# A change to a kernel

A Trainium2 kernel in Tile for eight cores. Each change is traced through the code before it is run; then its result is given, and at the end why.

## The inputs

From the reference program:

~~~python
kernel_name = 'mk_macaron_d1_jaxref_r4_ecf8da'
~~~

The reference program's inputs, by name, type and shape, before any split over the cores:

~~~text
L0_attn_x: bfloat16 [2, 1024, 512]
L0_attn_w_q: bfloat16 [512, 512]
L0_attn_w_k: bfloat16 [512, 512]
L0_attn_w_v: bfloat16 [512, 512]
L0_attn_w_o: bfloat16 [512, 512]
L0_ffn_weight: bfloat16 [512, 512]
L0_ffn_bias: bfloat16 [512]
L0_ffn_ln_gamma: bfloat16 [512]
L0_ffn_ln_beta: bfloat16 [512]
~~~

## The kernel

This version passes the check below.

~~~python
import numpy as np
import ml_dtypes
import concourse.bass as bass
from concourse.bass_isa import ReduceOp as RO
import concourse.tile as tile
from concourse import mybir
from concourse.libnrt import ArmIdentity
from concourse.kernels.custom_comms.operand import get_peer_info
BF = mybir.dt.bfloat16
F32 = mybir.dt.float32
I16 = mybir.dt.int16
I32 = mybir.dt.int32
AF = mybir.ActivationFunctionType
AL = mybir.AluOpType
AX = mybir.AxisListType
ET = mybir.EngineType
SHIFT = 35.0
L_LO = 1e-25
L_HI = 1e33
LN_EPS = 1e-5
EPS_LL = 1e-10 / (1.0 + 1e-5)
HALF_LL = 0.5 * (1.0 + 1e-5) ** -0.5
SLOT = (0, 2, 1, 3)
SCALE = float(1.0 / np.sqrt(32.0))
def input_shard_spec():
    heads = (("core_b", "hbm"), None)
    return {
        "L0_attn_x": ("core_a", None, None),
        "L0_attn_w_q": heads,
        "L0_attn_w_k": heads,
        "L0_attn_w_v": heads,
    }
def _constants():
    ident = np.eye(128, dtype=np.float32)
    rot = np.zeros((128, 128), np.float32)
    for p in range(128):
        if p % 32 < 16:
            rot[p + 16, p] = -1.0
        else:
            rot[p - 16, p] = 1.0
    t = np.arange(1024, dtype=np.float32)
    inv = (1.0 / 10000.0 ** (np.arange(0, 32, 2, dtype=np.float32) / np.float32(32))).astype(np.float32)
    fr = np.outer(t, inv)
    emb = np.concatenate([fr, fr], -1)
    cos = np.tile(np.cos(emb).T, (4, 1))
    sin = np.tile(np.sin(emb).T, (4, 1))
    bf = ml_dtypes.bfloat16
    return (
        np.concatenate([ident, rot], 1).astype(bf),
        np.concatenate([cos, sin], 1).astype(np.float32),
    )
_BY = {}
for _k in range(128):
    _a = ArmIdentity(_k, n=128)
    _BY[_a.logical] = _a
def _peer(arm, r):
    dst = _BY[arm.logical - arm.logical % 8 + r].pa
    return get_peer_info(arm.pa, dst)
def kernel(tc, ins, outs):
    nc = tc.nc
    ident_np, trig_np = _constants()
    cst_d = nc.inline_tensor(ident_np, name="cst_tab")
    trig_d = nc.inline_tensor(trig_np, name="trig_tab")
    x_d = ins["L0_attn_x"][0]
    out_d = outs[0]
    with (
        tc.sbuf_pool(name="cpool", bufs=1) as cp,
        tc.sbuf_pool(name="wpool", bufs=1) as wp,
        tc.sbuf_pool(name="stat", bufs=4) as sp,
        tc.sbuf_pool(name="work", bufs=3) as wk,
        tc.sbuf_pool(name="probs", bufs=4) as pb,
        tc.psum_pool(name="psum", bufs=2) as pp,
    ):
        gat = [cp.tile([128, 4, 4, 128], BF, name="gat0"), cp.tile([128, 2, 4, 4, 64], BF, name="gat1")]
        PW = [128, 64, 64]
        crecv = [cp.tile([128, 4, PW[p]], BF, name=f"crecv{p}") for p in range(3)]
        yrecv = [cp.tile([128, 4 if p else 8, 512], BF, name=f"yrecv{p}") for p in range(3)]
        frecv = cp.tile([1, 8, 16], F32, name="frecv")
        crecv_x = cp.tile([128, 4, 256], BF, name="crecv_x")
        yrecv_x = cp.tile([128, 8, 2, 512], BF, name="yrecv_x")
        pid = nc.sync.partition_id()
        with tc.collective(
            replica_groups=[list(range(8))],
            shared_outs=[b[:] for b in (*gat, *crecv, *yrecv, frecv, crecv_x, yrecv_x)],
            sems=14,
        ) as cc:
            g_sem, c_sem, y_sem = cc.sems[0:2], cc.sems[2:5], (cc.sems[5:7], cc.sems[7:9], cc.sems[9:11])
            f_sem, cx_sem, yx_sem, g2_sem, g3_sem = cc.sems[11], c_sem[0], y_sem[0], cc.sems[12], cc.sems[13]
            def group_send(jobs, with_flag=False):
                total, ftotal = {}, set()
                for arm in tc.SwitchCoreId([ET.Pool], n=128):
                    me = arm.logical % 8
                    g, j = me // 4 * 4, me % 4
                    order = (j ^ 2, j ^ 3, j ^ 1, j) if SLOT[j] < 2 else (j ^ 1, j, j ^ 2, j ^ 3)
                    for k, (dst_of, src_of, recvs) in enumerate(jobs):
                        for r in order:
                            info = _peer(arm, g + r)
                            sem = next(sem for sem, senders, _ in recvs if j in senders)
                            cc.remote_dma(
                                dst_of(j), src_of(r), remote_sem=sem,
                                pid=info.peer_pid, routing_id=info.peer_routing_id,
                                dma_engine_mask=info.peer_dma_mask,
                            )
                        for q, (_, senders, _) in enumerate(recvs):
                            inc = sum(
                                bin(_peer(_BY[arm.logical - me + g + x], me).peer_dma_mask).count("1") for x in senders
                            )
                            total.setdefault((k, q), set()).add(inc)
                    if with_flag:
                        finc = 0
                        for r in range(8):
                            info = _peer(arm, r)
                            cc.remote_dma(
                                frecv[:, me, :], flag[:], remote_sem=f_sem, pid=info.peer_pid,
                                routing_id=info.peer_routing_id, dma_engine_mask=info.peer_dma_mask,
                            )
                            finc += bin(_peer(_BY[arm.logical - me + r], me).peer_dma_mask).count("1")
                        ftotal.add(finc)
                for k, (_, _, recvs) in enumerate(jobs):
                    for q, (sem, _, bufs) in enumerate(recvs):
                        assert len(total[k, q]) == 1, total
                        cc.wait_inc(sem, total[k, q].pop(), acquire=bufs, expected_ns=2200)
                if with_flag:
                    assert len(ftotal) == 1, ftotal
                    cc.wait_inc(f_sem, ftotal.pop(), acquire=[frecv[:]], expected_ns=2200)
            region = tc.manual_schedule(engines={ET.PE, ET.Activation, ET.DVE, ET.Pool})
            region.__enter__()
            wf = wp.tile([128, 4, 512], BF, name="wf")
            wv_ = ins["L0_ffn_weight"].rearrange("(o p) f -> p o f", p=128)
            cst = cp.tile([128, 256], BF, name="cst")
            nc.scalar.dma_start(out=wf[:, 0:2, :], in_=wv_[:, 0:2, :])
            nc.scalar.dma_start(out=wf[:, 2:4, :], in_=wv_[:, 2:4, :])
            nc.scalar.dma_start(out=cst[:], in_=cst_d[:, :])
            nc.scalar.preload_act_table_set("natural_log_exp_and_others")
            xs = cp.tile([128, 2, 512], BF, name="xs")
            j = pid % 4
            nc.sync.dma_start(out=xs[:, 0, :], in_=x_d[bass.ds((j % 2) * 256 + (j // 2) * 128, 128), :])
            nc.sync.dma_start(out=xs[0:64, 1, :], in_=x_d[bass.ds(j * 64 + 512, 64), :])
            nc.sync.dma_start(out=xs[64:128, 1, :], in_=x_d[bass.ds(j * 64 + 768, 64), :])
            gb = cp.tile([8, 128], BF, name="gb")
            nc.sync.dma_start(out=gb[0:4, :], in_=ins["L0_ffn_ln_gamma"].rearrange("(a p) -> a p", p=128))
            nc.sync.dma_start(out=gb[4:8, :], in_=ins["L0_ffn_ln_beta"].rearrange("(a p) -> a p", p=128))
            brow0 = cp.tile([1, 512], BF, name="brow0")
            nc.sync.dma_start(out=brow0[:], in_=ins["L0_ffn_bias"].rearrange("(a p) -> a p", a=1))
            wqkv = wp.tile([128, 3, 512], BF, name="wqkv")
            for i, n in enumerate(("L0_attn_w_k", "L0_attn_w_q", "L0_attn_w_v")):
                nc.sync.dma_start(out=wqkv[:, i, :], in_=ins[n][:, :])
            trig = cp.tile([128, 2, 1024], F32, name="trig")
            tv = trig_d[:, :].rearrange("p (a t) -> p a t", a=2)
            wo = wp.tile([128, 4, 512], BF, name="wo")
            nc.sync.dma_start(out=trig[:, :, 0:512], in_=tv[:, :, 0:512])
            nc.sync.dma_start(out=wo[:], in_=ins["L0_attn_w_o"].rearrange("(o p) f -> p o f", p=128))
            nc.sync.dma_start(out=trig[:, :, 512:1024], in_=tv[:, :, 512:1024])
            ident = cst[:, 0:128]
            rot = cst[:, 128:256]
            ones_f = cp.tile([128, 128], F32, name="ones_f")
            nc.vector.memset(ones_f[:], 1.0)
            ones_b = cp.tile([128, 128], BF, name="ones_b")
            nc.vector.memset(ones_b[:], 1.0)
            warm = cp.tile([128, 512], BF, name="warm_rhs")
            nc.vector.memset(warm[:], 0.0)
            eps_ll = cp.tile([128, 1], F32, name="eps_ll")
            nc.vector.memset(eps_ll[:], EPS_LL)
            eps_ln = cp.tile([128, 1], F32, name="eps_ln")
            nc.vector.memset(eps_ln[:], LN_EPS)
            nshift = cp.tile([128, 1], F32, name="nshift")
            nc.vector.memset(nshift[:], -SHIFT)
            mrow = cp.tile([128, 2, 128], BF, name="mrow")
            nc.gpsimd.memset(mrow[:], 0.0)
            nc.gpsimd.memset(mrow[:, 0, 64:128], 1.0)
            nc.gpsimd.memset(mrow[:, 1, 0:64], -1.0e30)
            vaug = cp.tile([128, 8, 4, 33], BF, name="vaug")
            nc.gpsimd.memset(vaug[:, :, :, 32:33], 1.0)
            def moments(src):
                n = src.shape[0]
                st = sp.tile([n, 6], F32, name="st", tag=f"st{n}")
                mv = sp.tile([n, 2], F32, name="mv", tag=f"mv{n}")
                nc.vector.bn_stats(st[:], src)
                nc.vector.bn_aggr(mv[:], st[:])
                return mv
            def rstd(mv, eps):
                n = mv.shape[0]
                rs = sp.tile([n, 1], F32, name="rs", tag=f"rs{n}")
                lnv = sp.tile([n, 1], F32, name="lnv", tag=f"lnv{n}")
                nc.scalar.activation(lnv[:], mv[:, 1:2], AF.Ln, bias=eps[0:n])
                nc.scalar.activation(rs[:], lnv[:], AF.Exp, scale=-0.5)
                return rs
            def ln_stats(src, eps):
                mv = moments(src)
                return mv, rstd(mv, eps)
            def dummy(n, where=None):
                if where is None:
                    where = pp.tile([128, 512], F32, name="warm", tag="big")[:]
                for _ in range(n):
                    nc.tensor.matmul(where, ones_b[:], warm[:], start=True, stop=True)
            def normed(src, mv, rs, tag):
                n = src.shape[0]
                xn = wk.tile([n, 512], BF, name="xn", tag=f"{tag}{n}", bufs=2)
                nc.vector.tensor_scalar(
                    out=xn[:], in0=src, scalar1=mv[:, 0:1], scalar2=rs[:], op0=AL.subtract, op1=AL.mult
                )
                return xn
            def transposed(xn, tag="m"):
                n = xn.shape[0]
                ps = pp.tile([128, 4, n], BF, name="t_ps", tag=tag)
                for ft in range(4):
                    nc.tensor.transpose(ps[:, ft, :], xn[:, ft * 128 : ft * 128 + 128], ident[0:n, 0:n])
                return ps
            def parts(xn, split, tag="m"):
                n = xn.shape[0]
                out = []
                for a, b in ((0, split), (split, 4)):
                    ps = pp.tile([128, b - a, n], BF, name="t_ps", tag=tag)
                    for ft in range(a, b):
                        nc.tensor.transpose(ps[:, ft - a, :], xn[:, ft * 128 : ft * 128 + 128], ident[0:n, 0:n])
                    out.append(ps)
                return out
            def normed_parts(src, mv, rs, split, tag):
                n = src.shape[0]
                xn = wk.tile([n, 512], BF, name="xn", tag=f"{tag}{n}", bufs=2)
                for c in (slice(0, 128 * split), slice(128 * split, 512)):
                    nc.vector.tensor_scalar(
                        out=xn[:, c], in0=src[:, c], scalar1=mv[:, 0:1], scalar2=rs[:], op0=AL.subtract, op1=AL.mult
                    )
                return xn
            brow = cp.tile([1, 512], BF, name="brow")
            nc.gpsimd.tensor_scalar(out=brow[:], in0=brow0[:], scalar1=0.5, scalar2=None, op0=AL.mult)
            asum = cp.tile([128, 3], F32, name="asum")
            junk = [wk.tile([128, 1024], BF, name=f"junk{i}", tag=f"junk{i}", bufs=1) for i in range(2)]
            wt_ps = []
            def w_transposes(os_):
                for o in os_:
                    for ft in range(4):
                        nc.tensor.transpose(
                            wt_ps[ft // 2][:, ft % 2, o * 128 : o * 128 + 128],
                            wf[:, o, ft * 128 : ft * 128 + 128], ident,
                        )
            def xt_evac(xt_ps):
                xt = wk.tile([128, 4, 128], BF, name="xt", tag="xt", bufs=2)
                for ft in range(4):
                    nc.scalar.activation(
                        xt[:, ft, :], xt_ps[:, ft, :], AF.Identity, scale=gcol[:, ft : ft + 1],
                        bias=gcol[:, 4 + ft : 5 + ft],
                    )
                return xt
            def ffn1(t, xt):
                for ft in range(4):
                    nc.tensor.matmul(ys[t][:], xt[:, ft, :], wt[:, ft, :], start=False, stop=(ft == 3))
            wti = wp.tile([128, 4, 512], I16, name="wti")
            wt = wp.tile([128, 4, 512], BF, name="wt")
            wT = wp.tile([128, 3, 4, 128], BF, name="wT")
            wR = wp.tile([128, 2, 4, 128], BF, name="wR")
            x1 = cp.tile([128, 2, 512], BF, name="x1")
            xn2t = [cp.tile([128, 4, 128], BF, name="xn2t0"), cp.tile([128, 2, 4, 64], BF, name="xn2t1")]
            g_job = [
                (lambda s: gat[0][:, SLOT[s]], lambda r: xn2t[0][:],
                 [(g_sem[0], (0, 2), [gat[0][:, 0:2]]), (g2_sem, (1, 3), [gat[0][:, 2:4]])]),
                (lambda s: gat[1][:, 0, s], lambda r: xn2t[1][:, 0], [(g_sem[1], range(4), [gat[1][:, 0]])]),
                (lambda s: gat[1][:, 1, s], lambda r: xn2t[1][:, 1], [(g3_sem, range(4), [gat[1][:, 1]])]),
            ]
            def rotated(i):
                src = wT[:, i].rearrange("p f (h a k) -> p (f h) a k", a=2, k=16)
                dst = wR[:, i].rearrange("p f (h a k) -> p (f h) a k", a=2, k=16)
                nc.vector.tensor_scalar(
                    out=dst[:, :, 0, :], in0=src[:, :, 1, :], scalar1=-1.0, scalar2=None, op0=AL.mult
                )
                nc.vector.tensor_copy(dst[:, :, 1, :], src[:, :, 0, :])
            ys = [pp.tile([128, 512], F32, name="y", tag="o") for _ in range(2)]
            spare = ys[1][:]
            dummy(7, spare)
            wt_ps += [pp.tile([128, 2, 512], BF, name="wt_ps", tag="big") for _ in range(2)]
            nc.scalar.activation(
                junk[0][:], wf[:, 0:2, :].rearrange("p a f -> p (a f)"), AF.Abs, accum_out=asum[:, 0:1]
            )
            nc.scalar.activation(junk[1][:, 0:512], wf[:, 2, :], AF.Abs, accum_out=asum[:, 1:2])
            nc.vector.tensor_reduce(
                out=asum[:, 2:3], in_=wf[:, 3, :], axis=AX.X, op=AL.add, apply_absolute_value=True
            )
            w_transposes((0, 1))
            mv0, rs0 = ln_stats(xs[:, 0, :], eps_ll)
            tot = pp.tile([128, 4], F32, name="tot", tag="m")
            nc.tensor.matmul(tot[:, 0:3], ones_f[:], asum[:], start=True, stop=True)
            w_transposes((2, 3))
            winv = cp.tile([128, 3], F32, name="winv")
            nc.vector.tensor_reduce(out=winv[:, 2:3], in_=tot[:, 0:3], axis=AX.X, op=AL.add)
            nc.vector.tensor_scalar(
                out=winv[:, 0:1], in0=winv[:, 2:3], scalar1=float(1.0 / (512 * 512)), scalar2=1e-5,
                op0=AL.mult, op1=AL.add,
            )
            nc.vector.reciprocal(winv[:, 1:2], winv[:, 0:1])
            gb_ps = pp.tile([128, 8], BF, name="gb_ps", tag="m")
            nc.tensor.transpose(gb_ps[:], gb[:], cst[0:8, 0:8])
            nc.tensor.matmul(ys[0][:], ident, xs[:, 0, :], start=True, stop=False)
            gcol = cp.tile([128, 8], F32, name="gcol")
            nc.vector.tensor_scalar(out=gcol[:, 0:4], in0=gb_ps[:, 0:4], scalar1=HALF_LL, scalar2=None, op0=AL.mult)
            nc.vector.tensor_scalar(out=gcol[:, 4:8], in0=gb_ps[:, 4:8], scalar1=0.5, scalar2=None, op0=AL.mult)
            for ft in range(2, 4):
                nc.scalar.activation(wti[:, ft, :], wt_ps[1][:, ft % 2, :], AF.Copy, scale=winv[:, 1:2])
            xn = normed(xs[:, 0, :], mv0, rs0, "xn")
            for ft in range(2):
                nc.vector.tensor_scalar(
                    out=wti[:, ft, :], in0=wt_ps[0][:, ft, :], scalar1=winv[:, 1:2], scalar2=None, op0=AL.mult,
                )
            dummy(1, spare)
            xt_ps = parts(xn, 2)
            dummy(4, spare)
            nc.tensor.matmul(ys[0][:], ones_b[0:1, :], brow[:], start=False, stop=False)
            def clip(ft):
                nc.vector.tensor_scalar(
                    out=wt[:, ft, :], in0=wti[:, ft, :], scalar1=-1.0, scalar2=1.0, op0=AL.max, op1=AL.min
                )
            xt = wk.tile([128, 4, 128], BF, name="xt", tag="xt", bufs=2)
            for ft in range(2):
                nc.scalar.activation(
                    xt[:, ft, :], xt_ps[0][:, ft, :], AF.Identity, scale=gcol[:, ft : ft + 1],
                    bias=gcol[:, 4 + ft : 5 + ft],
                )
            clip(0)
            clip(1)
            for ft in range(2, 4):
                nc.vector.tensor_scalar(
                    out=xt[:, ft, :], in0=xt_ps[1][:, ft - 2, :], scalar1=gcol[:, ft : ft + 1],
                    scalar2=gcol[:, 4 + ft : 5 + ft], op0=AL.mult, op1=AL.add,
                )
            clip(2)
            clip(3)
            dummy(1, spare)
            for ft in range(4):
                nc.tensor.matmul(ys[0][:], xt[:, ft, :], wt[:, ft, :], start=False, stop=(ft == 3))
            woT = wp.tile([128, 4, 512], BF, name="woT")
            woC = wp.tile([128, 4, 512], BF, name="woC")
            x1C = cp.tile([128, 512], BF, name="x1C")
            wtg = wp.tile([128, 4, 512], BF, name="wtg")
            bcol = cp.tile([128, 4, 128], BF, name="bcol")
            nc.gpsimd.tensor_copy(
                bcol[:], gcol[:, 4:8].rearrange("p (a b) -> p a b", b=1).to_broadcast([128, 4, 128])
            )
            zb = cp.tile([128, 512], F32, name="zb")
            zb2 = cp.tile([128, 256], F32, name="zb2")
            cmb = cp.tile([128, 4], BF, name="cmb")
            x1m = cp.tile([128, 1], BF, name="x1m")
            def prep_wo(half):
                w_ps = pp.tile([128, 2, 512], BF, name="wo_ps", tag="m")
                for o in range(4):
                    for f in range(2):
                        ft = 2 * half + f
                        nc.tensor.transpose(
                            w_ps[:, f, o * 128 : o * 128 + 128], wo[:, o, ft * 128 : ft * 128 + 128], ident
                        )
                return half, w_ps
            def evac_wo(state):
                half, w_ps = state
                nc.vector.tensor_copy(woT[:, 2 * half : 2 * half + 2, :], w_ps[:])
            def mean_wo():
                cm_ps = pp.tile([128, 4], F32, name="cm_ps", tag="m")
                for ft in range(4):
                    for o in range(4):
                        nc.tensor.matmul(
                            cm_ps[:, ft : ft + 1], wo[:, o, ft * 128 : ft * 128 + 128], ones_b[:, 0:1],
                            start=(o == 0), stop=(o == 3),
                        )
                cm = sp.tile([128, 4], F32, name="cm")
                nc.vector.tensor_scalar(out=cm[:], in0=cm_ps[:], scalar1=1.0 / 512, scalar2=None, op0=AL.mult)
                nc.gpsimd.tensor_copy(cmb[:], cm[:])
                return cm
            def prep_bias():
                nc.tensor.matmul(ys[1][:], ones_b[0:1, :], brow[:], start=True, stop=False)
                for ft in range(4):
                    nc.tensor.matmul(ys[1][:], bcol[:, ft, :], wt[:, ft, :], start=False, stop=(ft == 3))
            prep_bias()
            mv1 = moments(xs[:, 1, :])
            rs1 = rstd(mv1, eps_ll)
            mv2 = moments(ys[0][:])
            xn = normed(xs[:, 1, :], mv1, rs1, "xn")
            rs2 = rstd(mv2, eps_ln)
            xn2 = normed_parts(ys[0][:], mv2, rs2, 3, "xn2")
            xt_ps = transposed(xn, "big")
            w_ps = pp.tile([128, 4, 4, 128], BF, name="w_ps", tag="big")
            for i in range(3):
                for ft in range(4):
                    nc.tensor.transpose(w_ps[:, i, ft, :], wqkv[:, i, ft * 128 : ft * 128 + 128], ident)
            xt = wk.tile([128, 4, 128], BF, name="xt", tag="xt", bufs=2)
            def xt_part(fts):
                for ft in fts:
                    nc.scalar.activation(
                        xt[:, ft, :], xt_ps[:, ft, :], AF.Identity, scale=gcol[:, ft : ft + 1],
                        bias=gcol[:, 4 + ft : 5 + ft],
                    )
            nc.scalar.copy(zb[:], ys[1][:])
            xt_part((0, 1))
            xt2_ps = parts(xn2, 3)
            nc.scalar.copy(xn2t[0][:, 0:3, :], xt2_ps[0][:])
            xt_part((2, 3))
            nc.vector.tensor_copy(xn2t[0][:, 3:4, :], xt2_ps[1][:])
            def prep_weight(fts):
                for ft in fts:
                    nc.gpsimd.tensor_scalar(
                        out=wtg[:, ft, :], in0=wt[:, ft, :], scalar1=gcol[:, ft : ft + 1], scalar2=None, op0=AL.mult
                    )
            prep_weight((0, 1, 2))
            group_send(g_job[0:1])
            nc.tensor.matmul(ys[1][:], ident, xs[:, 1, :], start=True, stop=False)
            nc.tensor.matmul(ys[1][:], ones_b[0:1, :], brow[:], start=False, stop=False)
            w0 = prep_wo(0)
            ffn1(1, xt)
            nc.vector.tensor_copy(wT[:, 0], w_ps[:, 0])
            rotated(0)
            nc.vector.tensor_copy(wT[:, 1], w_ps[:, 1])
            nc.scalar.copy(wT[:, 2], w_ps[:, 2])
            nc.scalar.copy(x1[:, 0, :], ys[0][:])
            def centre_wo(cm):
                for ft in range(4):
                    nc.vector.tensor_scalar(
                        out=woC[:, ft, :], in0=woT[:, ft, :], scalar1=cm[:, ft : ft + 1], scalar2=None,
                        op0=AL.subtract,
                    )
            def centre_x1():
                mv = moments(x1[:, 1, :])
                nc.vector.tensor_scalar(
                    out=x1C[:], in0=x1[:, 1, :], scalar1=mv[:, 0:1], scalar2=None, op0=AL.subtract
                )
                nc.vector.tensor_copy(x1m[:], mv[:, 0:1])
            rotated(1)
            evac_wo(w0)
            mv3 = moments(ys[1][:])
            rs3 = rstd(mv3, eps_ln)
            nmr = sp.tile([128, 1], F32, name="nmr")
            nc.vector.tensor_scalar(
                out=nmr[:], in0=mv3[:, 0:1], scalar1=rs3[:], scalar2=-1.0, op0=AL.mult, op1=AL.mult
            )
            xn2b = wk.tile([128, 512], BF, name="xn", tag="xn2128", bufs=2)
            nc.scalar.activation(xn2b[:], ys[1][:], AF.Identity, scale=rs3[:], bias=nmr[:])
            def send_tile1():
                xt2_ps = transposed(xn2b, "o")
                for k in range(2):
                    nc.scalar.copy(xn2t[1][:, k], xt2_ps[:, :, 64 * k : 64 * k + 64])
                nc.vector.tensor_copy(x1[:, 1, :], ys[1][:])
                group_send(g_job[1:3])
            qk = [cp.tile([128, 1024], BF, name="kT"), cp.tile([128, 1024], BF, name="qT")]
            kT, qT = qk
            pend = {}
            def proj(which, g):
                ps = pp.tile([128, 2, 256], F32, name="pj", tag="m" if g else "big")
                for a, w in enumerate((wT,) if g else (wT, wR)):
                    for ft in range(4):
                        if g < 2:
                            tok = gat[0][:, 2 * g : 2 * g + 2, ft, :]
                        else:
                            tok = gat[1][:, g - 2, :, ft, :]
                        nc.tensor.matmul(ps[:, a, :], w[:, which, ft, :], tok, start=(ft == 0), stop=(ft == 3))
                if g:
                    sb = wk.tile([128, 256], BF, name="pj_sb", tag="pj_sb")
                    if g == 1:
                        nc.scalar.copy(sb[:], ps[:, 0, :])
                    else:
                        nc.vector.tensor_copy(sb[:], ps[:, 0, :])
                    pend[which, g] = (ps, sb)
                else:
                    pend[which, g] = (ps, None)
            def rope(which, g):
                ps, sb = pend.pop((which, g))
                cs = slice(256 * g, 256 * g + 256)
                if sb is not None:
                    nc.tensor.matmul(ps[:, 1, :], rot, sb[:], start=True, stop=True)
                tmp = wk.tile([128, 2, 256], F32, name="tmp", tag="tmp")
                nc.vector.tensor_tensor(out=tmp[:], in0=ps[:, 0:2, :], in1=trig[:, :, cs], op=AL.mult)
                eng = nc.gpsimd if which == 0 else nc.vector
                eng.tensor_tensor(out=qk[which][:, cs], in0=tmp[:, 0, :], in1=tmp[:, 1, :], op=AL.add)
            def vproj(g, n=2):
                ps = pp.tile([128, 4, 128], F32, name="vps", tag="o" if g < 2 else "m")
                for k in range(n):
                    for ft in range(4):
                        if g < 2:
                            nc.tensor.matmul(
                                ps[:, k, :], gat[0][:, 2 * g + k, ft, :], wT[:, 2, ft, :],
                                start=(ft == 0), stop=(ft == 3),
                            )
                            continue
                        for b in range(2):
                            nc.tensor.matmul(
                                ps[64 * b : 64 * b + 64, k, :],
                                gat[1][:, g - 2, 2 * k + b, ft, :],
                                wT[:, 2, ft, :], start=(ft == 0), stop=(ft == 3),
                            )
                for k in range(0, n, 2):
                    nc.vector.tensor_copy(
                        vaug[:, 2 * g + k : 2 * g + k + 2, :, 0:32],
                        ps[:, k : k + 2, :].rearrange("p k (h d) -> p k h d", h=4),
                    )
            PIECES = [[(0, 1), (2, 3)], [(4, 5)], [(6, 7)]]
            ctxT = [cp.tile([128, 256 * len(g)], BF, name=f"ctxT{p}") for p, g in enumerate(PIECES)]
            CHUNKS = {
                (0, 1): [[0, 1]], (2, 3): [[0, 1], [2, 3]], (4, 5): [[0, 1], [2, 3], [4, 5]],
                (6, 7): [[0, 1], [2, 3], [4, 5], [6, 7]],
            }
            UNITS = [(grp, kts, pair) for grp in CHUNKS for kts in CHUNKS[grp] for pair in range(2)]
            o_tiles = {}
            probs = {}
            def scores(i):
                grp, kts, pair = UNITS[i]
                s_ps = pp.tile([128, 2, 512], F32, name="s_ps", tag="big")
                segs = []
                col = 0
                for kt in kts:
                    qs = [q for q in grp if q >= kt]
                    n = 128 * len(qs)
                    for hh in range(2):
                        h = 2 * pair + hh
                        hp = slice(32 * h, 32 * h + 32)
                        kc = kT[hp, kt * 128 : kt * 128 + 128]
                        c0, q0 = col, qs[0] * 128
                        if kt in grp:
                            nc.tensor.matmul(
                                s_ps[:, hh, col : col + 128], mrow[hp.start : hp.start + 1, 0, :],
                                mrow[hp.start : hp.start + 1, 1, :], start=True, stop=False,
                            )
                            nc.tensor.matmul(
                                s_ps[:, hh, col : col + 128], kc, qT[hp, q0 : q0 + 128], start=False, stop=True
                            )
                            c0, q0 = c0 + 128, q0 + 128
                        if c0 < col + n:
                            nc.tensor.matmul(
                                s_ps[:, hh, c0 : col + n], kc, qT[hp, q0 : (qs[-1] + 1) * 128], start=True, stop=True
                            )
                    for q in qs:
                        segs.append((kt, q, col))
                        col += 128
                pt = pb.tile([128, 2, 512], BF, name="pt", tag="pt")
                nc.scalar.activation(pt[:, :, 0:col], s_ps[:, :, 0:col], AF.Exp, bias=nshift[:], scale=SCALE)
                probs[i] = (pt, segs)
            def open_bank(grp):
                if grp not in o_tiles:
                    bank = pp.tile([128, 512], F32, name="o_ps", tag="o")
                    o_tiles[grp] = [bank[:, 0:264].rearrange("p (a h d) -> p a h d", a=2, h=4), 0, bank]
            def weigh(i):
                grp, kts, pair = UNITS[i]
                open_bank(grp)
                o_ps = o_tiles[grp][0]
                total = 4 * sum(q + 1 for q in grp)
                pt, segs = probs.pop(i)
                for kt, q, c0 in segs:
                    for hh in range(2):
                        h = 2 * pair + hh
                        k = o_tiles[grp][1]
                        nc.tensor.matmul(
                            o_ps[:, grp.index(q), h, :], pt[:, hh, c0 : c0 + 128], vaug[:, kt, h, :],
                            start=(k == 0), stop=(k == total - 1),
                        )
                        o_tiles[grp][1] += 1
            def keep_warm(grp, n):
                open_bank(grp)
                for _ in range(n):
                    nc.tensor.matmul(
                        o_tiles[grp][2][:, 264:512], ones_b[:], warm[:, 0:248], start=o_tiles[grp][1] == 0,
                        stop=o_tiles[grp][1] == 0,
                    )
            def to_ctx(cq, dst):
                n = cq.shape[1]
                c_ps = pp.tile([128, n, 128], BF, name="c_ps", tag="m")
                for i in range(n):
                    nc.tensor.transpose(c_ps[:, i, :], cq[:, i, :], ident)
                nc.vector.tensor_copy(dst.rearrange("p (n t) -> p n t", n=n), c_ps[:])
            eq = cp.tile([128, 4, 8], BF, name="eq")
            flag = cp.tile([1, 16], F32, name="flag")
            def normalise(k):
                grp = (2 * k, 2 * k + 1)
                o_ps = o_tiles[grp][0]
                ls = o_ps[:, :, :, 32:33]
                rl = sp.tile([128, 2, 4, 1], F32, name="rl", tag="rl")
                nc.vector.reciprocal(rl[:], ls)
                cq = wk.tile([128, 2, 4, 32], BF, name="cq", tag="cq")
                nc.vector.tensor_tensor(
                    out=cq[:], in0=o_ps[:, :, :, 0:32], in1=rl[:].to_broadcast([128, 2, 4, 32]), op=AL.mult
                )
                pend["n", k], pend["l", k] = cq, rl
            def check_sums(k):
                rl = pend.pop(("l", k))
                lc = sp.tile([128, 2, 4, 1], F32, name="lc", tag="lc")
                nc.vector.tensor_scalar(
                    out=lc[:], in0=rl[:], scalar1=1.0 / L_LO, scalar2=1.0 / L_HI, op0=AL.min, op1=AL.max
                )
                nc.vector.tensor_tensor(
                    out=eq[:, k].rearrange("p (a b c) -> p a b c", a=2, c=1), in0=lc[:], in1=rl[:], op=AL.is_equal
                )
            def context(k):
                cq = pend.pop(("n", k))
                p = max(k - 1, 0)
                to_ctx(
                    cq[:].rearrange("p a h d -> p a (h d)"),
                    ctxT[p][:, 256 * (k % 2) : 256 * (k % 2) + 256] if p == 0 else ctxT[p][:],
                )
            def exact():
                ctx_x = cp.tile([128, 4, 256], BF, name="ctx_x")
                vd = cp.tile([128, 8, 128], BF, name="vd")
                nc.gpsimd.tensor_copy(vd[:].rearrange("p k (h d) -> p k h d", h=4), vaug[:, :, :, 0:32])
                for q in range(8):
                    qm = wk.tile([128, 4, 128], BF, name="qm", tag="qm", bufs=2)
                    nc.gpsimd.memset(qm[:], 0.0)
                    for h in range(4):
                        hp = slice(32 * h, 32 * h + 32)
                        nc.gpsimd.tensor_copy(qm[hp, h, :], qT[hp, 128 * q : 128 * q + 128])
                    sc = wk.tile([128, 8, 512], F32, name="sc", tag="sc", bufs=1)
                    pt = wk.tile([128, 8, 512], BF, name="ptx", tag="ptx", bufs=1)
                    top = wk.tile([128, 512], F32, name="top", tag="top", bufs=1)
                    for kt in range(q + 1):
                        st = pp.tile([128, 4, 128], F32, name="sT", tag="big")
                        nc.tensor.matmul(st[:], kT[:, 128 * kt : 128 * kt + 128], qm[:], start=True, stop=True)
                        nc.scalar.copy(sc[:, kt, :], st[:].rearrange("p h t -> p (h t)"))
                        if kt == q:
                            nc.vector.memset(
                                sc[64:128, kt, :].rearrange("p (h t) -> p h t", h=4)[:, :, 0:64], -1.0e30
                            )
                        if kt == 1:
                            nc.vector.tensor_tensor(out=top[:], in0=sc[:, 0, :], in1=sc[:, 1, :], op=AL.max)
                        elif kt:
                            nc.vector.tensor_tensor(out=top[:], in0=top[:], in1=sc[:, kt, :], op=AL.max)
                    mx = wk.tile([128, 512], F32, name="mx", tag="mx", bufs=1)
                    nc.gpsimd.partition_all_reduce(mx[:], top[:] if q else sc[:, 0, :], 128, RO.max)
                    c2 = pp.tile([128, 4, 128], F32, name="c2", tag="m")
                    ls = wk.tile([128, 512], F32, name="ls", tag="ls", bufs=1)
                    for kt in range(q + 1):
                        nc.vector.tensor_tensor(out=sc[:, kt, :], in0=sc[:, kt, :], in1=mx[:], op=AL.subtract)
                        nc.scalar.activation(pt[:, kt, :], sc[:, kt, :], AF.Exp, scale=SCALE)
                        nc.tensor.matmul(
                            c2[:].rearrange("p h t -> p (h t)"), vd[:, kt, :], pt[:, kt, :],
                            start=(kt == 0), stop=(kt == q),
                        )
                        if kt == 0:
                            nc.vector.tensor_copy(ls[:], pt[:, 0, :])
                        else:
                            nc.vector.tensor_tensor(out=ls[:], in0=ls[:], in1=pt[:, kt, :], op=AL.add)
                    l2 = wk.tile([128, 4, 128], F32, name="l2", tag="l2", bufs=1)
                    nc.gpsimd.partition_all_reduce(l2[:].rearrange("p h t -> p (h t)"), ls[:], 128, RO.add)
                    r2 = wk.tile([128, 4, 128], F32, name="r2", tag="r2", bufs=1)
                    nc.vector.reciprocal(r2[:], l2[:])
                    for h in range(4):
                        hp = slice(32 * h, 32 * h + 32)
                        if q < 4:
                            to, shape = ctx_x[hp, SLOT[q], 0:128], lambda a: a
                        else:
                            r, col = 2 * (q % 2), 128 + 64 * (q // 2 - 2)
                            to, shape = ctx_x[hp, r : r + 2, col : col + 64], lambda a: a.rearrange("p (a t) -> p a t", a=2)
                        nc.vector.tensor_tensor(out=to, in0=shape(c2[hp, h, :]), in1=shape(r2[hp, h, :]), op=AL.mult)
                return ctx_x
            def piece_job(p):
                w = PW[p]
                def mine(r):
                    r = r if p else SLOT[r]
                    return ctxT[p][:, r * w : r * w + w]
                return (lambda s: crecv[p][:, s, :], mine, [(c_sem[p], range(4), [crecv[p][:]])])
            def project(cr, t, part, o=None):
                if part == 0:
                    o = pp.tile([128, 512], F32, name="op", tag="o")
                    nc.tensor.matmul(o[:], ident, x1[:, t, :], start=True, stop=False)
                for s in ((0, 1), (2, 3))[part]:
                    nc.tensor.matmul(o[:], cr[:, s, :], woT[:, s, :], start=False, stop=(s == 3))
                return o
            def tail_moments(o):
                mv = moments(o[:])
                return o, mv
            def tail_scale(state):
                o, mv = state
                return o, mv, rstd(mv, eps_ll)
            def tail_norm(state):
                o, mv, rs = state
                return o, normed(o[:], mv, rs, "xn")
            def tail_res(state):
                x2z = wk.tile([128, 512], F32, name="x2z", tag="x2z", bufs=2)
                nc.vector.tensor_tensor(out=x2z[:], in0=state[0][:], in1=zb[:], op=AL.add)
                return x2z
            def tail_in(state):
                o, xn = state
                xt_ps = transposed(xn)
                xt = wk.tile([128, 4, 128], BF, name="xt", tag="xt", bufs=2)
                nc.vector.tensor_copy(xt[:], xt_ps[:])
                return pp.tile([128, 512], F32, name="y2", tag="o"), xt
            def tail_mm(state, fts):
                y, xt = state
                for ft in fts:
                    nc.tensor.matmul(y[:], xt[:, ft, :], wtg[:, ft, :], start=(ft == 0), stop=(ft == 3))
            def tail_out(state, x2z):
                y, xt = state
                yo = wk.tile([128, 512], BF, name="yo", tag="yo128", bufs=2)
                for c in (slice(0, 256), slice(256, 512)):
                    nc.vector.tensor_tensor(out=yo[:, c], in0=y[:, c], in1=x2z[:, c], op=AL.add)
                return yo
            def split_bias():
                nc.gpsimd.tensor_copy(zb2[0:64, :], zb[0:64, 0:256])
                nc.gpsimd.tensor_copy(zb2[64:128, :], zb[64:128, 256:512])
            def project_of(p, part, o=None):
                return project(crecv[p], 0, part, o)
            def residual_T(p, hf):
                ps = pp.tile([128, 2, 512], F32, name="x_ps", tag="big")
                for f in range(2):
                    cs = slice(128 * (2 * hf + f), 128 * (2 * hf + f) + 128)
                    nc.tensor.matmul(
                        ps[:, 0, 64 * f : 64 * f + 64], x1C[:, cs], cst[:, 64 * (p - 1) : 64 * p],
                        start=(f == 0), stop=False,
                    )
                return ps
            def project_T(p, hf, ps=None):
                ps = residual_T(p, hf) if ps is None else ps
                for f in range(2):
                    cs = slice(128 * (2 * hf + f), 128 * (2 * hf + f) + 128)
                    for r in range(4):
                        nc.tensor.matmul(
                            ps[:, 0, 64 * f : 64 * f + 64], woC[:, r, cs], crecv[p][:, r, :],
                            start=False, stop=(f == 1 and r == 3),
                        )
                return ps
            def centred(x_ps, both):
                xT = wk.tile([128, 4, 64], BF, name="xT", tag="xT", bufs=2)
                sq = wk.tile([128, 4, 64], BF, name="sq", tag="sq", bufs=2)
                for k in range(2):
                    h = slice(2 * k, 2 * k + 2)
                    src = x_ps[k][:, 0, 0:128].rearrange("p (a b) -> p a b", a=2)
                    if both or k:
                        nc.scalar.copy(xT[:, h, :], src)
                        nc.scalar.activation(sq[:, h, :], src, AF.Square)
                    else:
                        nc.vector.tensor_copy(xT[:, h, :], src)
                        nc.vector.tensor_tensor(out=sq[:, h, :], in0=xT[:, h, :], in1=xT[:, h, :], op=AL.mult)
                return xT, sq
            HV = (slice(0, 64), slice(64, 128))
            def means(p):
                m_ps = pp.tile([128, 1], F32, name="m_ps", tag="o")
                for hv in HV:
                    nc.tensor.matmul(m_ps[hv], cst[:, 64 * (p - 1) : 64 * p], x1m[:], start=True, stop=False)
                for r in range(4):
                    for hv in HV:
                        nc.tensor.matmul(m_ps[hv], crecv[p][:, r, :], cmb[:, r : r + 1], start=False, stop=(r == 3))
                mean = sp.tile([128, 1], F32, name="mean", tag="mean64")
                nc.scalar.copy(mean[:], m_ps[:])
                return mean
            def residual(xT):
                o = pp.tile([128, 256], F32, name="op", tag="m")
                for f in range(2):
                    for k, hv in enumerate(HV):
                        nc.tensor.matmul(
                            o[hv, 128 * f : 128 * f + 128], xT[:, 2 * k + f, :], ident, start=True, stop=True
                        )
                return o
            def row_scale(sq, x_ps):
                v_ps = x_ps[0][:, 1, 0:1]
                for ft in range(4):
                    for hv in HV:
                        nc.tensor.matmul(v_ps[hv], sq[:, ft, :], ones_b[:, 0:1], start=(ft == 0), stop=(ft == 3))
                lnv = sp.tile([128, 1], F32, name="lnv", tag="lnv64")
                rs = sp.tile([128, 1], F32, name="rs", tag="rs64")
                nc.scalar.activation(lnv[:], v_ps, AF.Ln, scale=1.0 / 512, bias=eps_ll[:])
                nc.scalar.activation(rs[:], lnv[:], AF.Exp, scale=-0.5)
                return rs
            def ffn2(xT, rs, o, mean):
                z = wk.tile([128, 256], F32, name="z", tag="z", bufs=2)
                nc.vector.scalar_tensor_tensor(
                    out=z[:], in0=o[:], scalar=mean[:], in1=zb2[:], op0=AL.add, op1=AL.add
                )
                yo = wk.tile([128, 256], BF, name="yo", tag="yo64", bufs=2)
                y = pp.tile([128, 256], F32, name="y2", tag="o")
                for ft in range(4):
                    for k, hv in enumerate(HV):
                        nc.tensor.matmul(
                            y[hv, :], xT[:, ft, :], wtg[:, ft, 256 * k : 256 * k + 256], start=(ft == 0), stop=(ft == 3)
                        )
                nc.vector.scalar_tensor_tensor(out=yo[:], in0=y[:], scalar=rs[:], in1=z[:], op0=AL.mult, op1=AL.add)
                return yo
            def send_out(p, yo):
                for arm in tc.SwitchCoreId([ET.Pool] if p else [ET.Pool, ET.SP], n=128):
                    me = arm.logical % 8
                    info = _peer(arm, 0)
                    if p == 0 and me == 0:
                        nc.sync.dma_start(out=out_d[0, 0 : PW[0], :], in_=yo[:])
                        continue
                    slot = me if p else me // 4 * 4 + SLOT[me % 4]
                    for h, hv in enumerate(HV):
                        cs = slice(256 * h, 256 * h + 256)
                        if p:
                            dst, src = yrecv[p][HV[slot % 2], slot // 2, cs], yo[hv, :]
                        else:
                            dst, src = yrecv[p][:, slot, cs], yo[:, cs]
                        cc.remote_dma(
                            dst, src, remote_sem=y_sem[p][me // 4], pid=info.peer_pid,
                            routing_id=info.peer_routing_id, dma_engine_mask=info.peer_dma_mask,
                        )
            def store_out(p, batches=(0, 1), part=None):
                t0 = (0, 512, 768)[p]
                n = 2 if p else 4
                for arm in tc.SwitchCoreId([ET.Pool, ET.SP], n=128):
                    if arm.logical % 8:
                        continue
                    for b in batches:
                        lo = 0 if p else 1 - b
                        inc = sum(
                            bin(_peer(_BY[arm.logical + 4 * b + r], 0).peer_dma_mask).count("1")
                            for r in range(lo, 4)
                        )
                        inc *= 2
                        got = yrecv[p][:, n * b + lo : n * b + n, :]
                        if part != 1:
                            cc.wait_inc(y_sem[p][b], inc, acquire=[got])
                        g0, g1 = (lo, n) if part is None else (lo, lo + 1) if part == 0 else (lo + 1, n)
                        dst = out_d[b, t0 + 128 * g0 : t0 + 128 * g1, :]
                        nc.sync.dma_start(
                            out=dst.rearrange("(j p) f -> p j f", p=128), in_=yrecv[p][:, n * b + g0 : n * b + g1, :]
                        )
            H = {}
            fill = {
                0: lambda: (proj(1, 2), proj(0, 2), prep_weight((3,)), split_bias()),
                1: lambda: (rope(1, 2), rope(0, 2)),
                2: lambda: (H.update(w=prep_wo(1)), normalise(0), check_sums(0), evac_wo(H["w"])),
                3: lambda: vproj(2),
                4: lambda: context(0),
                5: lambda: (normalise(1), proj(1, 3)),
                6: lambda: (check_sums(1), rope(1, 3)),
                7: lambda: proj(0, 3),
                8: lambda: (rope(0, 3), H.update(a=project_of(0, 0))),
                9: lambda: (
                    project_of(0, 1, H["a"]), H.update(a=tail_moments(H["a"])), H.update(x=tail_res(H["a"])),
                ),
                10: lambda: H.update(a=tail_scale(H["a"])),
                11: lambda: (normalise(2), vproj(3), H.update(a=tail_norm(H["a"]))),
                12: lambda: (context(2), group_send([piece_job(1)]), H.update(cm=mean_wo())),
                14: lambda: (
                    tail_mm(H["a"], (2, 3)), centre_x1(), send_out(0, tail_out(H["a"], H["x"])), centre_wo(H["cm"]),
                ),
                16: lambda: keep_warm((6, 7), 1),
                17: lambda: keep_warm((6, 7), 2),
            }
            mid = {
                6: lambda: (context(1), group_send([piece_job(0)])),
                13: lambda: H.update(a=tail_in(H["a"])),
                14: lambda: tail_mm(H["a"], (0, 1)),
            }
            proj(0, 0)
            proj(1, 0)
            rope(0, 0)
            rope(1, 0)
            proj(0, 1)
            proj(1, 1)
            send_tile1()
            scores(0)
            rope(1, 1)
            scores(1)
            rope(0, 1)
            vproj(0, 4)
            scores(2)
            for i in range(len(UNITS)):
                if i + 3 < len(UNITS):
                    scores(i + 3)
                mid.get(i, lambda: None)()
                weigh(i)
                fill.get(i, lambda: None)()
            normalise(3)
            xpB = [project_T(1, hf) for hf in range(2)]
            xB, sqB = centred(xpB, True)
            store_out(0, (0,), 0)
            context(3)
            group_send([piece_job(2)])
            mB = means(1)
            store_out(0, (0,), 1)
            gate = cp.tile([1, 16], BF, name="gate")
            nc.sync.dma_start(out=gate[:], in_=ctxT[2][0:1, 0:16])
            store_out(0, (1,))
            check_sums(2)
            oB = residual(xB)
            rsB = row_scale(sqB, xpB)
            yB = ffn2(xB, rsB, oB, mB)
            xrC = [residual_T(2, hf) for hf in range(2)]
            send_out(1, yB)
            store_out(1, (1, 0))
            check_sums(3)
            x_ps = [project_T(2, hf, xr) for hf, xr in enumerate(xrC)]
            xC, sqC = centred(x_ps, False)
            mC = means(2)
            oC = residual(xC)
            rsC = row_scale(sqC, x_ps)
            yC = ffn2(xC, rsC, oC, mC)
            cnt = pp.tile([1, 32], F32, name="cnt", tag="o")
            nc.tensor.matmul(cnt[:], ones_b[:, 0:1], eq[:].rearrange("p a b -> p (a b)"), start=True, stop=True)
            bad = sp.tile([1, 1], F32, name="bad")
            nc.vector.tensor_reduce(out=bad[:], in_=cnt[:], axis=AX.X, op=AL.add)
            nc.vector.tensor_scalar(
                out=flag[:], in0=bad[:].to_broadcast([1, 16]), scalar1=4095.5, scalar2=None, op0=AL.is_lt
            )
            send_out(2, yC)
            cc.remote_dma_broadcast_einops(frecv[:], flag[:], remote_sem=f_sem, repeat="R p f -> S p R f")
            cc.wait_inc(f_sem, 16, acquire=[frecv[:]], expected_ns=2200)
            anybad = sp.tile([1, 1], F32, name="anybad")
            nc.vector.tensor_reduce(
                out=anybad[:], in_=frecv[:].rearrange("p a b -> p (a b)"), axis=AX.X, op=AL.add
            )
            flag_i = sp.tile([1, 1], I32, name="flag_i")
            nc.vector.tensor_copy(flag_i[:], anybad[:])
            store_out(2)
            v = nc.values_load(flag_i[:])
            with tc.If(v > 0):
                ctx_x = exact()
                group_send([(lambda s: crecv_x[:, s, :], lambda r: ctx_x[:, r, :], [(cx_sem, range(4), [crecv_x[:]])])])
                y_x = cp.tile([128, 2, 512], BF, name="y_x")
                for t in range(2):
                    cr = crecv_x[:, :, 128 * t : 128 * t + 128]
                    o = project(cr, t, 0)
                    project(cr, t, 1, o)
                    st = tail_in(tail_norm(tail_scale(tail_moments(o))))
                    x2z = tail_res((o,))
                    tail_mm(st, range(4))
                    yt = tail_out(st, x2z)
                    nc.vector.tensor_copy(y_x[:, t, :], yt[:])
                for arm in tc.SwitchCoreId([ET.Pool, ET.SP], n=128):
                    me = arm.logical % 8
                    info = _peer(arm, 0)
                    cc.remote_dma(
                        yrecv_x[:, me], y_x[:], remote_sem=yx_sem[me // 4], pid=info.peer_pid,
                        routing_id=info.peer_routing_id, dma_engine_mask=info.peer_dma_mask,
                    )
                    if me == 0:
                        for b in range(2):
                            inc = sum(
                                bin(_peer(_BY[arm.logical + 4 * b + r], 0).peer_dma_mask).count("1")
                                for r in range(4)
                            )
                            got = yrecv_x[:, 4 * b : 4 * b + 4]
                            cc.wait_inc(yx_sem[b], inc, acquire=[got])
                            for r in range(4):
                                t0 = 128 * SLOT[r]
                                nc.sync.dma_start(out=out_d[b, t0 : t0 + 128, :], in_=got[:, r, 0, :])
                            for t0, rows in ((512, 0), (768, 64)):
                                nc.sync.dma_start(
                                    out=out_d[b, t0 : t0 + 256, :].rearrange("(j p) f -> p j f", p=64),
                                    in_=got[rows : rows + 64, :, 1, :],
                                )
            region.__exit__(None, None, None)
~~~

## The check

Each version is built for the chip and then run in the instruction-level simulator with its race detector on. The run must end, and the outputs must be finite and agree with the reference within bounds. A version can fail by a data race, a semaphore race, a deadlock, NaN or inf, wrong values, a read of memory that it has not written, or a refusal by the build. The simulator fills memory that was never written with NaN and refuses most reads of bytes that still belong to an earlier tile. Tile gives a tile its slot at its first write; tiles of one tag take their slots in the order in which the code first writes them, while other ready work may be reordered; a deadlock over slots is found when the kernel is built.

## Change 1, to the kernel above

~~~diff
--- before.py
+++ after.py
@@ -880,7 +880,7 @@
             bad = sp.tile([1, 1], F32, name="bad")
             nc.vector.tensor_reduce(out=bad[:], in_=cnt[:], axis=AX.X, op=AL.add)
             nc.vector.tensor_scalar(
-                out=flag[:], in0=bad[:].to_broadcast([1, 16]), scalar1=4095.5, scalar2=None, op0=AL.is_lt
+                out=flag[:], in0=bad[:].to_broadcast([1, 16]), scalar1=5000.0, scalar2=None, op0=AL.is_lt
             )
             send_out(2, yC)
             cc.remote_dma_broadcast_einops(frecv[:], flag[:], remote_sem=f_sem, repeat="R p f -> S p R f")
~~~

### Trace

1. The diff has one hunk. In the write of `flag[:]` ([1,16] F32), the `AL.is_lt` immediate goes from 4095.5 to 5000.0. Shapes, tags, banks and semaphores stay as they were. The value goes on through `frecv`, `anybad`, `flag_i` and `v` to `tc.If(v > 0)`.

2. Which value results? `eq` is [128,4,8] of `is_equal` results, each 0 or 1. `cnt` sums over partitions and `bad` over 32 columns, so at most 128·32 = 4096. 4096 < 5000 is always true, so every flag is 1.0. `frecv` holds 8·16 ones, `anybad` = 128, `flag_i` = 128, and all cores enter the If. The branch is now the last writer of all output rows and must be traced as live code.

3. Does `exact()` compute the right attention? For q=0, kt=0: `qm` holds each head's 32 rows in its own column block and zeros elsewhere, so `kT.T @ qm` gives keys × (head, query). The memset masks keys 64..127 against queries 0..63 when `kt == q`, which is the block that `mrow` masks in the main path. `top` is not written for q=0, but the reduce takes `top[:] if q else sc[:, 0, :]`. For q=1, `kt == 1` writes it first, after the mask. At q=7, `sc` and `ptx` fill slots 0..7. Softmax subtracts `mx`, so `l2` is positive and finite. No unwritten read or NaN arises.

4. PSUM: `sT` is 512 F32 columns, one bank, in tag "big". `c2` is one bank in "m", accumulated from `start=(kt == 0)` to `stop=(kt == q)`. The Trainium skill's PSUM page says `first_mm` clears only its own bank, so the `sT` starts leave `c2`'s bits alone. The final multiply reads one PSUM input (`c2`) and one SBUF input (`r2`), which is legal.

5. Is the layout right per destination? q<4 goes to `ctx_x[hp, SLOT[q], 0:128]`: q=1 goes to core 2, whose `x_d` start is 0·256+1·128 = 128. q=4 goes to cores 0 and 1, columns 128..191; q=7 to cores 2 and 3, columns 192..255. These match `j*64+512` and `j*64+768`. All 4·256 columns get written.

6. The exchange: each core s writes `crecv_x[:, s, :]` on four peers, and the wait covers `range(4)`, acquiring the whole buffer. `project` uses `cr[:, s, :]` with `woT[:, s, :]`; halves 0 and 1 were evacuated by `evac_wo` earlier. `wtg` 0..2 come from the first `prep_weight` and 3 from fill 0. `x1[:, 1]` is written in `send_tile1`, and `zb` earlier. Tag "o" has two slots: `op` and `y2` for t=0; t=1's `op` follows the last read by `tail_res`. This closes.

7. Do reused semaphores race? `cx_sem` is `c_sem[0]` and `yx_sem` is `y_sem[0]`. Core 4 could raise `y_sem[0][1]` on core 0 once it holds core 0's flag. Core 0 issues that flag after `store_out(0, (1,))`. The only printed work there is `cc.wait_inc` and `nc.sync.dma_start`, yet the switch lists `ET.Pool`, which points to the wait sitting on Pool, ahead of the broadcast in Pool's order. The body of `wait_inc` is not printed, so this remains the weakest link. `c_sem[0]` was waited in mid 6, in `group_send`, whose switch is Pool alone.

8. Counts: the old `y_sem[0]` wait doubled its count for two half sends; the new one has a single send per core, `range(4)` without doubling, core 0 included through its own `remote_dma`. They agree.

9. Output rows: r=1 goes to row 128·2 = 256, its slot. The second tile maps 64-row pieces to 512+64j and 768+64j. These rewrite rows that `store_out` wrote from SP. The skill's DMA page says one queue does not order two DMAs, so a completion wait must come from the dependency tracking on `out_d`, which sees both writes in program order. Nothing printed bypasses it.

10. Weighing: the change forces the fallback everywhere, and the fallback recomputes the same function with complete buffers and consistent counts. The riskiest new access is the reuse of `y_sem[0]`, closed by the Pool waits preceding `remote_dma_broadcast_einops`; second is the rewriting of `out_d`. The forecast is a pass, with remaining risk in a race.

Verdict before the run: it passes the check (chance of passing: 77 in 100).

### Result

The version failed with a semaphore race.

~~~text
concourse.bass_interp.WorkerRaceCondition: Worker process crashed during simulation: 1 (exit code 1)
Worker 1 raised bass_rust.SemaphoreRace: core 0 (I-6254) increments semaphore 106:collective_5_88 from 96 to 112 and is ordered neither after SP (I-16780)'s wait for it >= 96 nor after core 2 (I-3491) (incremented it to 16), core 2 (I-3492) (incremented it to 32), core 1 (I-3489) (incremented it to 48), core 3 (I-3493) (incremented it to 64), core 1 (I-3490) (incremented it to 80), core 3 (I-3494) (incremented it to 96), which that wait counted: on hardware it may land first and be what that wait saw instead.
~~~

## Trying a fix

Step 7 named this reuse but closed it with a Pool wait that does not exist. The counts fit `y_sem[0][0]`, which is `cc.sems[5]`: cores 1, 2 and 3 make two half sends each, 6·16 = 96. I-16780 is then likely the SP wait behind `store_out(0, (0,), 0)`, and I-6254 core 0's own send of `y_x` on `yx_sem[0]`, the same semaphore. `cc.wait_inc` runs nothing on Pool; only the SP copy out of `yrecv[0]` waits. Core 0's flag, `v` and the Pool send hang on PE, DVE and `f_sem`, never on that copy. The 5000.0 immediate makes this send run. Peers' sends, and `yx_sem[1]` on `y_sem[0][1]`, have the same gap. `cx_sem` does not: PE waits for `c_sem[0]` in `project_of(0, 0)`, before the `cnt` matmul behind the flags. The repair must keep the late increments off counts that SP waits for; two semaphores of their own cure both batches without delaying the send.

~~~diff
--- before.py
+++ after.py
@@ -83,8 +83,8 @@
             replica_groups=[list(range(8))],
             shared_outs=[b[:] for b in (*gat, *crecv, *yrecv, frecv, crecv_x, yrecv_x)],
-            sems=14,
+            sems=16,
         ) as cc:
             g_sem, c_sem, y_sem = cc.sems[0:2], cc.sems[2:5], (cc.sems[5:7], cc.sems[7:9], cc.sems[9:11])
-            f_sem, cx_sem, yx_sem, g2_sem, g3_sem = cc.sems[11], c_sem[0], y_sem[0], cc.sems[12], cc.sems[13]
+            f_sem, cx_sem, yx_sem, g2_sem, g3_sem = cc.sems[11], c_sem[0], cc.sems[14:16], cc.sems[12], cc.sems[13]
             def group_send(jobs, with_flag=False):
                 total, ftotal = {}, set()
~~~

The fallback output sends now raise semaphores that no earlier wait counts, so both batches on core 0 wait only for their four senders. `c_sem[0]` stays shared, but each core's PE wait precedes its flag, and every fallback send follows all eight flags. The new risk is the semaphore budget for two more. A fault further down the forced fallback, such as the second writes to `out_d` or its values, may also have been hidden. A pass is likelier. Chance of passing: 80 in 100.

The patched version passed the check.

The run confirms that the fallback, forced by 5000.0 and still executed, passes once its output sends have `cc.sems[14:16]`; the patched version was not run on a chip. The patch cures the fault on both batches and adds no wait. It gives up only two more semaphores. Keeping `cx_sem` on `c_sem[0]` held in the same run. Separate semaphores were not the only possible repair, as the plan's "must" has it: sends ordered after the SP waits, or after the increments that those waits counted, would also meet the rule (not run). The two edits were tested only together.

## Why change 1 failed

The deciding rule is the settled one on eight cores: a wait for at least a count tolerates a later increment only if that increment is ordered after the wait or after the increments it counted, and `cc.wait_inc` supplies no such order by itself. The kernel before the change has the same reuse, but its flags stay zero for these inputs and the branch is not taken.

An early store of incomplete rows would be rewritten by the fallback, whose cumulative count still needs every arrival (not run). On a chip this failure does no shown harm, and only the checker objects, though its message speaks of hardware.

The trace in hindsight. Step 7 found the right reuse and closed it wrongly: "which points to the wait sitting on Pool, ahead of the broadcast in Pool's order". `ET.Pool` in the switch's list was taken as a sign of a Pool wait, though by the settled rule `wait_inc` on a slot of `cc.sems` holds no engine without `block_collective=True`, which no printed call passes. The printed reader is `nc.sync.dma_start`, so the order had to run from that wait on SP, or from the six increments it counted, to the send of `y_x`; following `eq`, `cnt`, `flag` and `anybad` shows no such link.

The step also tested only core 4 on `y_sem[0][1]`, and left out core 0's send to itself. Its claim that `c_sem[0]` "was waited in mid 6" is false too: `group_send` does switch on Pool alone, but its `cc.wait_inc` stands after that switch and only announces the count. Step 10 repeats the Pool claim. Step 8's totals hold, but equal counts do not order an increment after an earlier wait.

To carry over. When a change makes a dormant branch run, find for each semaphore it reuses the engine that actually reads or writes the `acquire` buffer and so waits. Then trace a dependency to every later increment, the core's send to itself included, either from that wait or from the increments that the wait counted.
